# A change to a kernel

A Trainium2 kernel in raw Bass. Each change is traced through the code before it is run; then its result is given, and at the end why.

## The inputs

The reference program's inputs, by name, type and shape:

~~~text
L0_attn_x: float32 [8, 256, 256]
L0_attn_qkv_w: float32 [768, 256]
L0_attn_qkv_norm_w: float32 [256]
L0_attn_proj_w: float32 [256, 256]
L0_attn_proj_norm_w: float32 [256]
L0_attn_norm_w: float32 [256]
L0_attn_s: float32 [16]
L0_ffn_gate_w: float32 [256, 64]
L0_ffn_bias: float32 [64]
L0_ffn_w_gate: float32 [64, 256, 96]
L0_ffn_w_up: float32 [64, 256, 96]
L0_ffn_w_down: float32 [64, 96, 256]
L0_ffn_ws_gate: float32 [256, 96]
L0_ffn_ws_up: float32 [256, 96]
L0_ffn_ws_down: float32 [96, 256]
L0_c: float32 [8, 256]
L0_wmod: float32 [256, 1536]
~~~

## The kernel

This version passes the check below. Parts that the changes do not touch are left out, as marked.

~~~python
from contextlib import ExitStack
import concourse.bass as bass
from concourse import mybir
ALU = mybir.AluOpType
ACT = mybir.ActivationFunctionType
F32 = mybir.dt.float32
BF16 = mybir.dt.bfloat16
U32 = mybir.dt.uint32
AX_X = mybir.AxisListType.X
RADD = bass.bass_isa.ReduceOp.add
P = 128
B, N, C = 8, 256, 256
HEADS, HD = 16, 16
T = 128
NT = N // T
KC = C // P
HPJ = HEADS // KC
E, TOPK, F = 64, 6, 96
G, KG = 8, 4
EG = E // G
# ... lines 21 to 29 stand in the diff
EPS_O = 1e-6
ROUTE_SCALE = 2.5
# ... lines 32 to 35 left out
def spread(ap, at, n):
    dims = [list(d) for d in ap.ap]
    dims.insert(at, [0, n])
    return bass.AP(ap.tensor, ap.offset, dims)
def seen(eng, sem, count):
    if isinstance(count, int) and count <= 0:
        return
    eng.wait_ge(sem, count)
def adaln_attention_moe(nc, x, qkv_w, qkv_norm_w, proj_w, proj_norm_w, norm_w, s, gate_w, bias,
                        w_gate, w_up, w_down, ws_gate, ws_up, ws_down, c, wmod, out):
    with ExitStack() as ctx:
        def sb(name, shape, dt=F32):
            return ctx.enter_context(nc.sbuf_tensor(name, shape, dt))
# ... lines 49 to 55 stand in the diff
        ones_bf = sb("ones_bf", [P, P], BF16)
        half_exp = sb("half_exp", [P, 2, 2])
        diff = sb("diff", [P, T])
# ... lines 59 to 65 stand in the diff
        s_part = sb("s_part", [P, KC])
        neg_s = sb("neg_s", [P, HEADS])
# ... lines 68 to 77 left out
        gate_sb = sb("gate_sb", [P, KC, E])
        ws_gu = sb("ws_gu", [P, KC, 2, F])
        ws_d = sb("ws_d", [F, C])
        bias_row = sb("bias_row", [P, E])
        row_base = sb("row_base", [P, E])
# ... lines 83 to 96 left out
        gb_all = sb("gb_all", [P, B, C])
# ... lines 98 to 100 left out
        ve1 = sb("ve1", [P, NT])
        rstd1 = sb("rstd1", [P, NT])
# ... lines 103 to 115 left out
        scm = sb("scm", [P, 4, KC, 2, T])
# ... lines 117 to 124 left out
        ve2 = sb("ve2", [P, NT])
        rstd2 = sb("rstd2", [P, NT])
        z2 = sb("z2", [P, NT, C])
        h2s = sb("h2s", [P, NT, C])
        h2row = [sb(f"h2row{i}", [P, NT, ROWW]) for i in range(2)]
        h2T = sb("h2T", [P, KC, N])
        pre = sb("pre", [P, B * NT, C])
        r_exp = sb("r_exp", [P, NT, E])
        r_den = sb("r_den", [P, NT, E])
        r_sig = sb("r_sig", [P, NT, E])
        r_sc = sb("r_sc", [P, NT, E])
# ... lines 136 to 141 left out
        e_val = sb("e_val", [P, NT, E])
        e_best = sb("e_best", [P, NT, 8])
        e_rep = sb("e_rep", [P, NT, E])
        sel = sb("sel", [P, NT, E])
        sel_bf = sb("sel_bf", [P, NT, E], BF16)
        carry = sb("carry", [P, NT, E], BF16)
        w_raw = sb("w_raw", [P, NT, E])
        w_sum = sb("w_sum", [P, NT])
        w_rec = sb("w_rec", [P, NT])
# ... lines 151 to 159 stand in the diff
        sh_g = sb("sh_g", [P, NT, C])
        eg = sb("eg", [P, RING, 2, KC, F])
# ... lines 162 to 169 stand in the diff
        e_gu = [s_gu[:, 0:P], s_gu[:, P:N]]
        e_h = [s_h[:, 0:P], s_h[:, P:N]]
        e_out = [oT[:, i].rearrange("p j t -> p (j t)") for i in range(NBUF)]
# ... lines 173 to 182 stand in the diff
        ps_s = ctx.enter_context(nc.psum_tensor("ps_s", [P, 4, 512], F32))
        ps_o = ctx.enter_context(nc.psum_tensor("ps_o", [P, 512], F32))
# ... lines 185 to 188 left out
        e_gups = [ps_s[:, i, 0:2 * P] for i in range(NBUF)]
# ... lines 190 to 193 left out
        shared_step
        slot_step
# ... lines 196 to 203 stand in the diff
        ln1_step ln1_ve ln1_rstd z1_ready xt_done mod_cur_ready hT_ready hsq_ready
        q_done q_taken k_done k_taken v_done v_taken kt_done rr_a rr2_ready a16_ready
# ... lines 206 to 208 left out
        ln2_step ln2_ve ln2_rstd z2_ready h2_mul h2_ready h2t_done h2T_ready
        lg_done lg_exp r1               selbf_ready
           w_ready carry_ready
# ... lines 212 to 218 stand in the diff
        x_t = x.rearrange("b (i p) c -> b p i c", p=P)
        out_t = out.rearrange("b (i p) c -> (b i) p c", p=P)
        wg_v = w_gate.rearrange("(r e) (p k) f -> r p e k f", e=2, k=KC)
# ... lines 222 to 228 stand in the diff
            with eng.Fori(0, (B - 4) // 2) as i:
                step(2 * i + 3, 1, i + 1, i + 1)
# ... lines 231 to 234 left out
        def pair_steps(eng, step):
            step(-1, 0, -1)
            step(0, 0, 0)
            with eng.Fori(0, (PAIRS - 2) // RING) as i:
                for m in range(1, 1 + RING):
                    step(RING * i + m, i, m)
            step(PAIRS - 1, 0, PAIRS - 1)
            step(PAIRS, 0, PAIRS)
        def turn(i, m, n):
            return RING // n * i + m // n
        def before(v, start):
            return isinstance(v, int) and v < start
        def at_end(v, end):
            return isinstance(v, int) and v >= end
        @block.sync
        def _(sp):
            sp.dma_start(c_sb[:], c).then_inc(S["ld_c"], 16)
            sp.dma_start(s_row[:], spread(s, 0, P)).then_inc(S["ld_small"], 16)
            for j in range(KC):
                for a in range(HPJ):
                    sp.dma_start(s_part[HD * a:HD * a + HD, j:j + 1], spread(s[HPJ * j + a:HPJ * j + a + 1], 0, HD)
                                 ).then_inc(S["ld_small"], 16)
            sp.dma_start(xa[:], x_t[0]).then_inc(S["ld_xa"], 16)
            sp.dma_start(gate_sb[:], gate_w.rearrange("(k p) e -> p k e", p=P)).then_inc(S["ld_gate"], 16)
            sp.dma_start(ws_gu[:, :, 0], ws_gate.rearrange("(k p) f -> p k f", p=P)).then_inc(S["ld_shared"], 16)
# ... lines 260 to 277 stand in the diff
                if not at_end(s, B - 1):
                    sp.wait_ge(S["z1_ready"], s + 1)
                    sp.dma_start(xa[:], x_t[s + 1]).then_inc(S["ld_xa"], 16)
                seen(sp, S["h2_ready"], s - 1)
                sp.dma_start(mod_b[par][:].rearrange("p a c -> p (a c)"),
# ... lines 283 to 289 stand in the diff
            for par in range(2):
                sp.wait_ge(S[f"st_rows{par}"], 16 * B // 2 * NT * TOPK)
            for q in range(NBUF):
                sp.dma_start(xr[q], rows_v[q]).then_inc(S[f"ld_xr{q}"], 16)
            def load_rows(q, buf):
# ... lines 295 to 317 stand in the diff
        def _(pool):
            g = nc.gpsimd
            last_row = g.to_reg(ROWS - 1)
            g.memset(zeros, 0.0).then_inc(S["c_zero"], 1)
            g.memset(ident[:], 0.0)
            g.memset(upper[:], 1.0)
# ... lines 324 to 330 stand in the diff
            g.memset(stat_w[:], 1.0)
# ... lines 332 to 337 stand in the diff
                   allow_small_or_imprecise_dtypes=True).then_inc(S["c_fill"], 1)
            pool.wait_ge(S["c_fill"], 1)
            g.affine_select(out=ident[:], in_=ident[:], pattern=[[-1, P]], compare_op=ALU.not_equal, fill=1.0,
                            base=0, channel_multiplier=1)
            g.affine_select(out=upper[:], in_=upper[:], pattern=[[1, P]], compare_op=ALU.is_ge, fill=0.0,
                            base=-1, channel_multiplier=-1)
            hb = head_block[:].rearrange("p (g e) -> p g e", e=HD)
            g.affine_select(out=hb, in_=hb, pattern=[[-HD, HPJ], [0, HD]], compare_op=ALU.is_ge, fill=0.0,
                            base=0, channel_multiplier=1).then_inc(S["c_shape"], 1)
            pool.wait_ge(S["c_shape"], 1)
            g.affine_select(out=hb, in_=hb, pattern=[[HD, HPJ], [0, HD]], compare_op=ALU.is_ge, fill=0.0,
                            base=HD - 1, channel_multiplier=-1).then_inc(S["c_shape"], 1)
# ... lines 350 to 353 left out
            g.affine_select(out=dv, in_=dv, pattern=[[0, HEADS], [1, T]], compare_op=ALU.is_ge, fill=0.0,
                            base=0, channel_multiplier=-1).then_inc(S["c_decay"], 1)
            def power(out_, in_, which, ready, done, n):
                pool.wait_ge(S[ready], n)
                g.tensor_tensor(out_, in_, half_exp[:, which], ALU.pow).then_inc(S[done], 1)
            def settle(at):
                return g.tensor_tensor(pool_pad[:, at:at + 1], half_exp[:, 0, 0:1], half_exp[:, 0, 0:1], ALU.add)
            def dispatch(b, par, tile):
                if tile == 0:
                    pool.wait_ge(S["slots_ready"], b + 1)
                    pool.wait_ge(S["w_ready"], b + 1)
                    pool.wait_ge(S["h2_ready"], b + 1)
                    settle(par)
                for j in range(TOPK):
                    g.indirect_dma_start(
                        out=rows_dram, out_offset=bass.IndirectOffsetOnAxis(ap=slot_ix[par][:, tile, j:j + 1], axis=0),
# ... lines 370 to 388 stand in the diff
                    pool.wait_ge(S["h2_mul"], s)
                    seen(pool, S["h2t_done"], s - 2)
                    seen(pool, S[f"st_rows{1 - par}"], 16 * NT * TOPK * hp)
                    g.tensor_tensor(h2row[1 - par][:, :, 0:C], h2s[:], spread(mod_b[1 - par][:, 1], 1, NT),
                                    ALU.add).then_inc(S["h2_ready"], 1)
            pool.wait_ge(S["ln1_ve"], 1)
            g.tensor_tensor(rstd1[:], ve1[:], half_exp[:, 0], ALU.pow).then_inc(S["ln1_rstd"], 1)
            pool.wait_ge(S["st_zero"], 16)
            pool.wait_ge(S["c_lam"], 1)
# ... lines 398 to 437 stand in the diff
            a.dma_start(qkv_raw, qkv_w.rearrange("(a p) c -> p a c", p=P)).then_inc(S["ld_qkvw"], 16)
            a.dma_start(proj_raw, proj_w.rearrange("(a p) c -> p a c", p=P)).then_inc(S["ld_projw"], 16)
# ... lines 440 to 443 left out
            a.dma_start(bias_row[:], spread(bias, 0, P)).then_inc(S["ld_norms"], 16)
            def copy(out_, in_, scale=1.0):
                return a.activation(out_, in_, ACT.Copy, scale=scale)
# ... lines 447 to 455 left out
            def norm1_out(b, par):
                act.wait_ge(S["xt_done"], b + 1)
                act.wait_ge(S["mod_cur_ready"], b + 1)
                seen(act, S["v_done"], b)
                seen(act, S["kt_done"], b)
                for j in range(KC):
                    last = a.activation(hT[:, j], ps_a[:, N * j:N * j + N], ACT.Identity,
                                        scale=mod_cur[par][:, 2 + j:3 + j], bias=mod_cur[par][:, j:j + 1])
                last.then_inc(S["hT_ready"], 1)
                for j in range(KC):
                    last = a.activation(hsq[:, j], ps_a[:, N * j:N * j + N], ACT.Square,
                                        scale=mod_cur[par][:, 2 + j:3 + j], bias=mod_cur[par][:, j:j + 1])
                last.then_inc(S["hsq_ready"], 1)
# ... lines 469 to 474 stand in the diff
                    copy(qT[:].rearrange("p j t -> p (j t)"), ps_a[:]).then_inc(S["q_taken"], 1)
                    act.wait_ge(S["k_done"], s + 1)
                    for i in range(2):
                        last = copy(k_eo[i][:].rearrange("p j t -> p (j t)"), ps_b[:], even_odd[:, i:i + 1])
# ... lines 479 to 481 left out
                    copy(v_full[:], ps_c[:, 0:C], rr2[:, 0:1])
                    for tile in range(NT):
                        vv = ps_c[:, C * tile:C * tile + C].rearrange("p (a q d) -> p a q d", q=2, d=HD)
                        for i in range(2):
                            last = copy(v_eo[i][:, tile, :, i], vv[:, :, i], rr2[:, tile:tile + 1])
                    last.then_inc(S["v_taken"], 1)
                if has_prev:
                    act.wait_ge(S["h2t_done"], s)
                    copy(h2T[:].rearrange("p j t -> p (j t)"), ps_a[:]).then_inc(S["h2T_ready"], 1)
                if cur:
                    act.wait_ge(S["pv1"], s + 1)
                    copy(oT[:].rearrange("p i j t -> p (i j t)"), ps_o[:])
                    a.activation(osq[:].rearrange("p i j t -> p (i j t)"), ps_o[:], ACT.Square).then_inc(S["o_taken"], 1)
                if has_prev:
                    act.wait_ge(S["lg_done"], s)
                    seen(act, S["r1"], s - 1)
                    a.activation(r_exp[:].rearrange("p i e -> p (i e)"), ps_b[:, 0:NT * E], ACT.Exp,
                                 scale=-1.0).then_inc(S["lg_exp"], 1)
                if not at_end(s, B - 1):
                    norm1_out(s + 1, 1 - par)
                if has_prev:
                    act.wait_ge(S["gu_done"], s)
                    seen(act, S["sg1"], s - 1)
                    a.activation(s_exp[:], ps_c[0:F, 0:N], ACT.Tanh, scale=0.5).then_inc(S["sg_exp"], 1)
# ... lines 506 to 509 left out
            def pair_step(q, i, m):
                if not before(q, 0) and not at_end(q, PAIRS):
                    act.wait_ge(S["gup"], q + 1)
                    a.activation(e_exp[m % NBUF], e_gups[m % NBUF][0:F, 0:P], ACT.Tanh,
                                 scale=0.5).then_inc(S["ge_exp"], 1)
                if not before(q, 1):
# ... lines 516 to 535 stand in the diff
            dve.wait_ge(S["m_exp"], 1)
            v.tensor_scalar(c_sig[:], c_sig[:], 1.0, None, ALU.add).then_inc(S["prologue_step"], 1)
# ... lines 538 to 542 left out
            v.tensor_reduce(abs_sum[:, 0:1], qkv_raw, mybir.AxisListType.XY, ALU.add, apply_absolute_value=True)
            dve.wait_ge(S["ld_projw"], 16)
            v.tensor_reduce(abs_sum[:, 1:2], proj_raw, mybir.AxisListType.XY, ALU.add,
# ... lines 546 to 556 left out
            v.tensor_scalar(even_odd[:, 0:1], part_bit[:], -1.0 / HD, 1.0, ALU.mult, ALU.add)
            v.tensor_tensor(q_scale[:, 0], norm_cols[:, 1], norm_cols[:, 1], ALU.mult).then_inc(S["prologue_step"], 1)
            dve.wait_ge(S["prologue_step"], 4)
            v.tensor_scalar(stat_w[:, :, 1], q_scale[:, 0], EPS_F, None, ALU.add)
# ... lines 561 to 572 left out
            v.tensor_scalar(proj_raw, proj_raw, w_inv[:, 1:2], MAGIC, ALU.mult, ALU.add).then_inc(S["prologue_step"], 1)
# ... lines 574 to 584 left out
            v.tensor_scalar(mc[:, 2 * B:4 * B], ps_o[:, 64 + 2 * B:64 + 4 * B], 1.0, None, ALU.add).then_inc(S["m_cols"], 1)
# ... lines 586 to 606 left out
            def settle():
                v.memset(pad[:], 0.0)
            def norm_stats(b, x_, bn, mv, ve, pre_):
# ... lines 610 to 618 left out
                v.tensor_scalar(ve[:], mv[:, :, 1], EPS_LN, None, ALU.add).then_inc(S[pre_ + "_ve"], 1)
# ... lines 620 to 632 left out
            def rms(b, par):
                dve.wait_ge(S["kt_done"], b + 1)
                v.tensor_scalar(rr_t[:], ps_a[:, C:C + NT], 1.0 / C, EPS_F, ALU.mult, ALU.add).then_inc(S["rr_a"], 1)
# ... lines 636 to 645 left out
            def state_block(b):
                dve.wait_ge(S["kv_done"], b + 1)
                seen(dve, S["pv1"], b)
                v.tensor_tensor(state[:], ps_b[:, 0:KC * P].rearrange("p (j m) -> p j m", j=KC),
                                spread(head_block[:], 1, KC), ALU.mult).then_inc(S["state_ready"], 1)
            def out_norms(b, par):
# ... lines 652 to 656 left out
                v.tensor_scalar(fin[:, 2], fin[:, 1], EPS_F * EPS_O, None, ALU.add).then_inc(S["factor_step"], 1)
# ... lines 658 to 661 left out
            def residual(b, par, hb):
# ... lines 663 to 671 left out
                v.tensor_tensor(x2[par][:], attn[:], xres[:], ALU.add).then_inc(S["x2_ready"], 1)
# ... lines 673 to 682 left out
            def router_scores(b):
                dve.wait_ge(S["lg_exp"], b + 1)
                v.tensor_scalar(r_den[:], r_exp[:], 1.0, None, ALU.add).then_inc(S["r1"], 1)
# ... lines 686 to 688 left out
                v.tensor_tensor(r_sc[:], r_sig[:], spread(bias_row[:], 1, NT), ALU.add).then_inc(S["route"], 1)
# ... lines 690 to 695 left out
            def router_choice(b, par):
                dve.wait_ge(S["route"], ROUTE_STEPS * b + 3)
                v.tensor_tensor(g_sum[:, :, 0:G], g_top[:, :, 0].rearrange("p (i g) -> p i g", i=NT),
                                g_top[:, :, 1].rearrange("p (i g) -> p i g", i=NT), ALU.add).then_inc(S["route"], 1)
# ... lines 700 to 714 left out
                v.tensor_scalar(g_pen[:], g_pick[:], -OUT, OUT, ALU.mult, ALU.add).then_inc(S["route"], 1)
                dve.wait_ge(S["route"], ROUTE_STEPS * b + 9)
                r4 = r_sc[:].rearrange("p i (g e) -> p i g e", g=G)
                v.tensor_tensor(e_val[:].rearrange("p i (g e) -> p i g e", g=G), r4, spread(g_pen[:], 3, EG),
                                ALU.add).then_inc(S["route"], 1)
                dve.wait_ge(S["route"], ROUTE_STEPS * b + 10)
                settle()
# ... lines 722 to 725 left out
                v.memset(e_best[:, :, TOPK:8], OUT).then_inc(S["route"], 1)
                dve.wait_ge(S["route"], ROUTE_STEPS * b + 12)
                settle()
# ... lines 729 to 732 left out
                v.scalar_tensor_tensor(out=sel[:].rearrange("p i (g e) -> p i g e", g=G),
                                       in0=e_rep[:].rearrange("p i (g e) -> p i g e", g=G), scalar=1.5 * OUT,
                                       in1=spread(g_pick[:], 3, EG), op0=ALU.is_lt, op1=ALU.mult
                                       ).then_inc(S["route"], 1)
                dve.wait_ge(S["route"], ROUTE_STEPS * b + 14)
                seen(dve, S["pos_done"], b)
                v.tensor_copy(sel_bf[:], sel[:]).then_inc(S["selbf_ready"], 1)
                v.tensor_tensor(w_raw[:], sel[:], r_sig[:], ALU.mult).then_inc(S["route"], 1)
                dve.wait_ge(S["selbf_ready"], b + 1)
                v.tensor_tensor(carry[:, 1], carry[:, 0], sel_bf[:, 0], ALU.add).then_inc(S["carry_ready"], 1)
                dve.wait_ge(S["route"], ROUTE_STEPS * b + 15)
                v.tensor_reduce(w_sum[:], w_raw[:], AX_X, ALU.add).then_inc(S["route"], 1)
                dve.wait_ge(S["route"], ROUTE_STEPS * b + 16)
                v.reciprocal(w_rec[:], w_sum[:]).then_inc(S["route"], 1)
# ... lines 747 to 753 stand in the diff
                dve.wait_ge(S["sg_exp"], b + 1)
                v.scalar_tensor_tensor(out=s_gu[:], in0=s_exp[:], scalar=1.0, in1=ps_c[0:F, 0:N], op0=ALU.add,
                                       op1=ALU.mult).then_inc(S["sg1"], 1)
                dve.wait_ge(S["sg1"], b + 1)
                v.scalar_tensor_tensor(out=s_h[:], in0=s_gu[:], scalar=0.5, in1=ps_c[0:F, N:2 * N], op0=ALU.mult,
                                       op1=ALU.mult).then_inc(S["sh_ready"], 1)
            def shared_out(b, par):
                dve.wait_ge(S["dn_done"], b + 1)
                dve.wait_ge(S["ld_gb"], 16)
                v.tensor_tensor(sh_g[:], ps_b[:].rearrange("p (i c) -> p i c", i=NT), spread(gb_all[:, b], 1, NT),
                                ALU.mult).then_inc(S["sh_gated"], 1)
                dve.wait_ge(S["sh_gated"], b + 1)
                v.tensor_tensor(pre[:, bass.ds(NT * b, NT)], sh_g[:], x2[par][:], ALU.add).then_inc(S["pre_ready"], 1)
            def slots(b, par):
                dve.wait_ge(S["pos_done"], b + 1)
                pos = ps_o[:, E:E + NT * E].rearrange("p (i e) -> p i e", i=NT)
                v.scalar_tensor_tensor(out=keep[:], in0=pos, scalar=float(CAP), in1=sel[:], op0=ALU.is_lt,
                                       op1=ALU.mult)
                v.tensor_tensor(row_key[:], spread(row_base[:], 1, NT), pos, ALU.subtract).then_inc(S["slot_step"], 1)
                v.tensor_tensor(carry[:, 0], carry[:, 1], sel_bf[:, 1], ALU.add)
                dve.wait_ge(S["slot_step"], 3 * b + 1)
                v.tensor_tensor(key[:], keep[:], row_key[:], ALU.mult).then_inc(S["slot_step"], 1)
# ... lines 776 to 786 stand in the diff
                has_prev = not before(s, 1) and not at_end(s, B + 1)
                has_two = not before(s, 2)
# ... lines 789 to 794 left out
                if not before(s, 3):
# ... lines 796 to 798 left out
                if cur:
# ... lines 800 to 802 left out
                if cur:
                    mask(s, 0)
                if cur:
# ... lines 806 to 810 left out
                if has_prev:
                    seen(dve, S["h2_mul"], s - 1)
                    norm_apply(s - 1, x2[1 - par], mv2, rstd2, z2, "ln2", "z2_ready")
# ... lines 814 to 823 left out
            dve.wait_ge(S["st_zero"], 16)
            token_steps(dve, step)
            slots(B - 1, 1)
            def pair_step(q, i, m):
                if not at_end(q, PAIRS - 1):
                    n = (m + 1) % NBUF
                    dve.wait_ge(S["xtp"], q + 2)
                    seen(dve, S["gup"], q)
                    v.tensor_copy(xt[n].rearrange("p k r -> p (k r)"), e_xt[n]).then_inc(S["xt_taken"], 1)
                if not before(q, 0) and not at_end(q, PAIRS):
                    n = m % NBUF
                    dve.wait_ge(S["ge_exp"], q + 1)
                    v.scalar_tensor_tensor(out=e_gu[n], in0=e_exp[n], scalar=1.0, in1=e_gups[n][0:F, 0:P],
                                           op0=ALU.add, op1=ALU.mult).then_inc(S["silu_step"], 1)
# ... lines 838 to 840 left out
                if not at_end(q, PAIRS - 1):
                    n = (m + 1) % NBUF
                    seen(dve, S["e_evac"], q)
# ... lines 844 to 872 stand in the diff
            pe.wait_ge(S["m_silu"], 1)
# ... lines 874 to 888 left out
            def norm1_transpose(b):
                pe.wait_ge(S["z1_ready"], b + 1)
                seen(pe, S["h2T_ready"], b - 1)
                seen(pe, S["rr_a"], b)
                seen(pe, S["klam_ready"], b)
                for j in range(KC):
                    for i in range(NT):
                        last = mm.transpose(ps_a[:, N * j + T * i:N * j + T * i + T], z1[:, i, P * j:P * j + P], ident[:])
# ... lines 897 to 1038 left out
            def step(s, par, h, hp):
                cur, nxt = not at_end(s, B), not at_end(s, B - 1)
# ... lines 1041 to 1056 left out
                if cur:
# ... lines 1058 to 1060 left out
                if cur:
# ... lines 1062 to 1072 left out
            def pair_step(q, i, m):
                if not at_end(q, PAIRS - 1):
                    n = (m + 1) % NBUF
                    pe.wait_ge(S[f"ld_xr{n}"], 16 * (turn(i, m + 1, NBUF) + 1))
                    seen(pe, S["xt_taken"], q)
                    for k in range(KC):
                        last = mm.transpose(e_xt[n][:, P * k:P * k + P], xr[n][:, k:C:KC], ident[:])
                    last.then_inc(S["xtp"], 1)
# ... lines 1081 to 1087 stand in the diff
                                col = P * g_ + SLOTS * half
                                last = mm.matmul(e_gups[n][0:F, col:col + SLOTS], w[:, slot, half, k],
# ... lines 1090 to 1092 left out
                if not before(q, 1):
                    n, slot = (m - 1) % NBUF, (m - 1) % RING
                    pe.wait_ge(S["gh_ready"], q)
                    for half in range(2):
                        last = mm.matmul(e_dn[n][SLOTS * half:SLOTS * half + SLOTS, :],
                                         e_h[n][:, SLOTS * half:SLOTS * half + SLOTS],
                                         ed[:, slot, half], start=True, stop=True)
                    last.then_inc(S["dnp"], 1)
# ... lines 1101 to 1104 left out
def kernel(**inputs):
# ... lines 1106 to 1110 left out
    for name in _INS:
        a = np.ascontiguousarray(inputs[name])
        arrays[f"in_{name}"] = a
        args.append(nc.dram_tensor(f"in_{name}", a.shape, mybir.dt.from_np(a.dtype), kind="ExternalInput").ap())
# ... lines 1115 to 1118 left out
~~~

## The check

Each version is built for the chip and then run in the instruction-level simulator with its race detector on. The run must end, and the outputs must be finite and agree with the reference within bounds. A version can fail by a data race, a semaphore race, a deadlock, NaN or inf, wrong values, a read of memory that it has not written, or a refusal by the build. The simulator fills memory that was never written with NaN and refuses most reads of bytes that still belong to an earlier tile.

## Change 1, to the kernel above

~~~diff
--- before.py
+++ after.py
@@ -21,9 +21,13 @@
 CAP = 2 * (256 * TOPK // E)
 SLOTS = 64
 ROWS = E * SLOTS
-ROWW = C + E
+KEYS = C + E
+TKEY = KEYS + 8
+ROWW = 336
+YROWS = B * N * TOPK
 PAIRS = E // 2
 RING = 10
+YBUF = 4
 NBUF = 2
 EPS_F = 1.1920928955078125e-07
 EPS_LN = 1e-5
@@ -49,7 +53,7 @@
         def sem(name):
             return ctx.enter_context(nc.semaphore(name))
         rows_dram = nc.dram_tensor("rows_dram", [ROWS, ROWW], F32, kind="Internal").ap()
-        eout_dram = nc.dram_tensor("eout_dram", [ROWS, C], F32, kind="Internal").ap()
+        y_dram = nc.dram_tensor("y_dram", [YROWS, C], F32, kind="Internal").ap()
         mod_dram = nc.dram_tensor("mod_dram", [B, 4 * C], F32, kind="Internal").ap()
         ident = sb("ident", [P, P])
         upper = sb("upper", [P, P], BF16)
@@ -59,7 +63,9 @@
         t_left = sb("t_left", [P, 1])
         part_ix = sb("part_ix", [P, 1], U32)
         part_bit = sb("part_bit", [P, 1], U32)
-        zero_row = sb("zero_row", [P, C])
+        y_zeros = sb("y_zeros", [P, 1024])
+        slot_key = sb("slot_key", [P, PAIRS])
+        token_key = sb("token_key", [P, B * NT])
         trow = sb("trow", [P, T])
         decay = sb("decay", [P, 4, KC, 2, T])
         s_row = sb("s_row", [P, HEADS])
@@ -151,9 +157,7 @@
         keep = sb("keep", [P, NT, E])
         row_key = sb("row_key", [P, NT, E])
         key = sb("key", [P, NT, E])
-        key_top = sb("key_top", [P, NT, 8])
         slot_ix = [sb(f"slot_ix{i}", [P, NT, 8], U32) for i in range(2)]
-        slot_all = sb("slot_all", [P, B * NT, 8], U32)
         s_exp = sb("s_exp", [F, N])
         s_gu = sb("s_gu", [F, N])
         s_h = sb("s_h", [F, N])
@@ -162,8 +166,13 @@
         eu = sb("eu", [P, RING, 2, KC, F])
         ed = sb("ed", [F, RING, 2, C])
         pad = sb("pad", [P, 1])
-        pool_pad = sb("pool_pad", [P, 4])
+        pool_pad = sb("pool_pad", [P, 5])
         wcol = [sb(f"wcol{i}", [P, 1]) for i in range(NBUF)]
+        larger = sb("larger", [P, 8])
+        rank = [sb(f"rank{i}", [P, 1]) for i in range(NBUF)]
+        y_base = [sb(f"y_base{i}", [P, 1]) for i in range(NBUF)]
+        y_pos = sb("y_pos", [P, 1])
+        y_row = [sb(f"y_row{i}", [P, 1], U32) for i in range(NBUF)]
         xr = [h2row[0][:, 0], h2row[1][:, 0]]
         xt = [attn[:, i].rearrange("p (k r) -> p k r", k=KC) for i in range(NBUF)]
         e_exp = [s_exp[:, 0:P], s_exp[:, P:N]]
@@ -173,10 +182,8 @@
         qkv_raw = eg[:, 0:4].rearrange("p a b k f -> p (a b k f)")[:, 0:6 * C].rearrange("p (a c) -> p a c", a=6)
         proj_raw = eg[:, 4:6].rearrange("p a b k f -> p (a b k f)")[:, 0:2 * C].rearrange("p (a c) -> p a c", a=2)
         wmod_sb = eu[:, 0:8].rearrange("p a b k f -> p (a b k f)").rearrange("p (k n) -> p k n", k=2)
-        zeros = scm[:, 0:2].rearrange("p r j q t -> p (r j q t)")
-        gath = [g for g in (
-            eg[:, 0:4].rearrange("p a b k f -> p (a b k f)").rearrange("p (j c) -> p j c", j=TOPK),
-            eg[:, 4:8].rearrange("p a b k f -> p (a b k f)").rearrange("p (j c) -> p j c", j=TOPK))]
+        zeros = scm[:].rearrange("p r j q t -> p (r j q t)")[:, 0:4 * ROWW]
+        y_in = [w[:, 4 * i:4 * i + 4].rearrange("p a b k f -> p (a b k f)") for w in (eg, eu) for i in range(2)]
         ysum = [z1[:, i] for i in range(2)]
         ygb = [h2s[:, i] for i in range(2)]
         yout = [z2[:, i] for i in range(2)]
@@ -196,8 +203,8 @@
         factor_step
         route
         ld_small ld_norms ld_c ld_wmod ld_qkvw ld_projw ld_gate ld_shared ld_xa ld_xres ld_modb0 ld_modb1 ld_gb
-        ld_first pairs_landed ld_xr0 ld_xr1 st_mod st_zero st_rows0 st_rows1 st_eout0 st_eout1
-        st_gath0 st_gath1 st_y0 st_y1
+        e_free st_fill ld_y0 ld_y1 ld_y2 ld_y3 y_taken ld_xr0 ld_xr1 st_mod st_zero st_rows0 st_rows1 st_put0 st_put1
+        st_y0 st_y1
         c_zero c_fill c_shape c_neg c_decay0 c_decay c_lam   c_misc
         q_abs q_all     q_tern q_tp q_sc q_w
         m_exp   m_silu m_tp m_ct m_mm m_cols m_rows0    m_rows
@@ -212,7 +219,7 @@
         gu_done sg_exp sg1   sh_ready dn_done sh_gated pre_ready
         pos_done    slots_ready
         xtp xt_taken wcol_ready gup ge_exp    gh_ready dnp e_evac
-        y_ix y_settled y_zero y_sum y_gb y_out
+        settled put_step put_pos put_row rank_step y_sum y_gb y_out
         """.split() + [f"ld_slot{i}" for i in range(RING)]
         S = {n: sem(n) for n in names}
         block = ctx.enter_context(nc.Block())
@@ -222,7 +229,8 @@
         wu_v = w_up.rearrange("(r e) (p k) f -> r p e k f", e=2, k=KC)
         wd_v = w_down.rearrange("(r e) f c -> r f e c", e=2)
         rows_v = rows_dram.rearrange("(r p) c -> r p c", p=P)
-        eout_v = eout_dram.rearrange("(r p) c -> r p c", p=P)
+        fill_v = y_dram.rearrange("(b p r) c -> b p (r c)", b=B, p=P).rearrange("b p (a n) -> b p a n", n=1024)
+        y_v = y_dram.rearrange("(t p j) c -> t p (j c)", p=P, j=TOPK)
         def token_steps(eng, step):
             for s in range(3):
                 step(s, s % 2, s // 2, max(s - 1, 0) // 2)
@@ -260,18 +268,18 @@
             sp.dma_start(ws_gu[:, :, 1], ws_up.rearrange("(k p) f -> p k f", p=P)).then_inc(S["ld_shared"], 16)
             sp.dma_start(ws_d[:], ws_down).then_inc(S["ld_shared"], 16)
             sp.wait_ge(S["c_zero"], 1)
-            sp.dma_start(rows_dram.rearrange("(p r) c -> p (r c)", p=P).rearrange("p (a n) -> p a n", n=1024),
-                         spread(zeros, 1, ROWS // P * ROWW // 1024)).then_inc(S["st_zero"], 16)
+            sp.dma_start(rows_dram.rearrange("(p r) c -> p (r c)", p=P).rearrange("p (a n) -> p a n", n=4 * ROWW),
+                         spread(zeros, 1, ROWS // P // 4)).then_inc(S["st_zero"], 16)
             sp.wait_ge(S["m_rows"], 1)
             sp.dma_start(mod_dram, mod_rows[:]).then_inc(S["st_mod"], 16)
             sp.wait_ge(S["st_mod"], 16)
             sp.dma_start(gb_all[:], spread(mod_dram[:, 3 * C:4 * C], 0, P)).then_inc(S["ld_gb"], 16)
             sp.wait_ge(S["q_tp"], 1)
             sp.wait_ge(S["m_mm"], 1)
-            def load_pair(p):
-                sp.dma_start(eg[:, p], wg_v[p]).then_inc(S["ld_first"], 16)
-                sp.dma_start(eu[:, p], wu_v[p]).then_inc(S["ld_first"], 16)
-                sp.dma_start(ed[:, p], wd_v[p]).then_inc(S["ld_first"], 16)
+            def load_pair(p, slot):
+                sp.dma_start(eg[:, slot], wg_v[p]).then_inc(S[f"ld_slot{slot}"], 16)
+                sp.dma_start(eu[:, slot], wu_v[p]).then_inc(S[f"ld_slot{slot}"], 16)
+                sp.dma_start(ed[:, slot], wd_v[p]).then_inc(S[f"ld_slot{slot}"], 16)
             def step(s, par, h, hp):
                 if at_end(s, B):
                     return
@@ -283,7 +291,7 @@
                              spread(mod_dram[s, 0:3 * C], 0, P)).then_inc(S[f"ld_modb{par}"], 16)
                 if before(s, 3):
                     for p in range(RING * s // 3, RING * (s + 1) // 3):
-                        load_pair(p)
+                        load_pair(p, p)
                 seen(sp, S["x2_ready"], s)
                 sp.dma_start(xres[:], x_t[s]).then_inc(S["ld_xres"], 16)
             token_steps(sp, step)
@@ -295,23 +303,37 @@
                 sp.wait_ge(S["xtp"], q - NBUF + 1)
                 sp.wait_ge(S["wcol_ready"], q - NBUF + 1)
                 sp.dma_start(xr[buf], rows_v[q]).then_inc(S[f"ld_xr{buf}"], 16)
-            def store_rows(q, buf):
-                sp.wait_ge(S["e_evac"], q + 1)
-                sp.dma_start(eout_v[q], e_out[buf]).then_inc(S[f"st_eout{buf}"], 16)
-            load_rows(NBUF, 0)
-            TURNS = PAIRS // NBUF - 2
+            def load_ahead(q, slot):
+                sp.wait_ge(S["dnp"], q - LAG + 1)
+                load_pair(q + (RING - LAG), slot)
+            LAG = 4
+            for q in range(NBUF, LAG):
+                load_rows(q, q % NBUF)
+            TURNS = (PAIRS - RING) // RING
             with sp.Fori(0, TURNS) as i:
-                for u in range(NBUF):
-                    load_rows(NBUF * i + (u + NBUF + 1), (1 + u) % NBUF)
-                    store_rows(NBUF * i + u, u)
-            for q in range(NBUF * TURNS + NBUF + 1, PAIRS):
+                for m in range(LAG, LAG + RING):
+                    load_rows(RING * i + m, m % NBUF)
+                    load_ahead(RING * i + m, m - LAG)
+            for q in range(RING * TURNS + LAG, PAIRS):
                 load_rows(q, q % NBUF)
-            for q in range(NBUF * TURNS, PAIRS):
-                store_rows(q, q % NBUF)
-            with sp.Fori(0, B) as b:
-                for i in range(NT):
-                    sp.wait_ge(S["y_out"], NT * b + (i + 1))
-                    sp.dma_start(out_t[NT * b + i], yout[i]).then_inc(S[f"st_y{i}"], 16)
+                if q + RING - LAG < PAIRS:
+                    load_ahead(q, (q - LAG) % RING)
+            for n in range(NBUF):
+                sp.wait_ge(S[f"st_put{n}"], 16 * PAIRS // NBUF)
+            def load_y(t, buf):
+                sp.dma_start(y_in[buf], y_v[t]).then_inc(S[f"ld_y{buf}"], 16)
+            def store_out(t, i):
+                sp.wait_ge(S["y_out"], t + 1)
+                sp.dma_start(out_t[t], yout[i]).then_inc(S[f"st_y{i}"], 16)
+            for t in range(YBUF):
+                load_y(t, t)
+            with sp.Fori(0, B * NT // YBUF - 1) as i:
+                for m in range(YBUF):
+                    sp.wait_ge(S["y_sum"], YBUF * i + (m + 1))
+                    load_y(YBUF * i + (m + YBUF), m)
+                    store_out(YBUF * i + m, m % NT)
+            for t in range(B * NT - YBUF, B * NT):
+                store_out(t, t % NT)
             for i in range(NT):
                 sp.wait_ge(S[f"st_y{i}"], 16 * B + 16)
         @block.gpsimd
@@ -324,7 +346,7 @@
             g.memset(head_block[:], 1.0)
             g.memset(half_exp[:, 0], -0.5)
             g.memset(half_exp[:, 1], 0.5)
-            g.memset(zero_row[:], 0.0)
+            g.memset(y_zeros[:], 0.0)
             for i in range(2):
                 g.memset(v_eo[i][:], 0.0)
             g.memset(carry[:], 0.0)
@@ -332,6 +354,12 @@
             g.iota(part_ix[:], pattern=[[0, 1]], base=0, channel_multiplier=1)
             g.iota(t_left[:], pattern=[[0, 1]], base=T, channel_multiplier=-1, allow_small_or_imprecise_dtypes=True)
             g.iota(trow[:], pattern=[[1, T]], base=0, channel_multiplier=0, allow_small_or_imprecise_dtypes=True)
+            g.iota(slot_key[:], pattern=[[-P, PAIRS]], base=ROWS, channel_multiplier=-1,
+                   allow_small_or_imprecise_dtypes=True)
+            g.iota(token_key[:], pattern=[[-P * TOPK, B * NT]], base=YROWS, channel_multiplier=-TOPK,
+                   allow_small_or_imprecise_dtypes=True)
+            for i in range(2):
+                g.memset(h2row[i][:, :, TKEY:ROWW], 0.0)
             g.iota(row_base[:], pattern=[[-SLOTS, E]], base=ROWS, channel_multiplier=0,
                    allow_small_or_imprecise_dtypes=True)
             g.iota(diff[:], pattern=[[1, T]], base=0, channel_multiplier=-1,
@@ -370,19 +398,20 @@
                         in_=h2row[par][:, tile, :], in_offset=None, bounds_check=last_row,
                         oob_is_err=False).then_inc(S[f"st_rows{par}"], 16)
             def step(s, par, h, hp):
+                if not at_end(s, B - 1):
+                    power(rstd1[:], ve1[:], 0, "ln1_ve", "ln1_rstd", s + 2)
                 if not before(s, 1) and not at_end(s, B + 1):
                     power(fac[:], fin[:, 4], 1, "f5", "f_ready", s)
+                if not before(s, 3):
+                    dispatch(s - 3, 1 - par, 0)
+                    dispatch(s - 3, 1 - par, 1)
+                if not before(s, 1) and not at_end(s, B + 1):
+                    power(rstd2[:], ve2[:], 0, "ln2_ve", "ln2_rstd", s)
                 if not at_end(s, B):
                     pool.wait_ge(S["q_taken"], s + 1)
                     seen(pool, S["pv1"], s)
                     g.tensor_tensor(q_lam[:], qT[:, :, T:2 * T], lam_q[:], ALU.mult).then_inc(S["qlam_ready"], 1)
-                if not before(s, 3):
-                    dispatch(s - 3, 1 - par, 0)
-                    dispatch(s - 3, 1 - par, 1)
-                if not at_end(s, B - 1):
-                    power(rstd1[:], ve1[:], 0, "ln1_ve", "ln1_rstd", s + 2)
                 if not before(s, 1) and not at_end(s, B + 1):
-                    power(rstd2[:], ve2[:], 0, "ln2_ve", "ln2_rstd", s)
                     pool.wait_ge(S["z2_ready"], s)
                     pool.wait_ge(S[f"ld_modb{1 - par}"], 16 * (hp + 1))
                     g.tensor_tensor(h2s[:], z2[:], spread(mod_b[1 - par][:, 2], 1, NT), ALU.mult).then_inc(S["h2_mul"], 1)
@@ -398,40 +427,45 @@
             token_steps(pool, step)
             for tile in range(NT):
                 dispatch(B - 1, 1, tile)
-            def load_pair(p, slot):
-                pool.wait_ge(S["dnp"], p - RING + 1)
-                g.dma_start(eg[:, slot], wg_v[p]).then_inc(S[f"ld_slot{slot}"], 16)
-                g.dma_start(eu[:, slot], wu_v[p]).then_inc(S[f"ld_slot{slot}"], 16)
-                g.dma_start(ed[:, slot], wd_v[p]).then_inc(S[f"ld_slot{slot}"], 16)
-            def landed(slot, count):
-                pool.wait_ge(S[f"ld_slot{slot}"], 48 * count)
-                pool.sem_inc(S["pairs_landed"], 1)
-            pool.wait_ge(S["ld_first"], 48 * RING)
-            pool.sem_inc(S["pairs_landed"], RING)
-            with pool.Fori(1, PAIRS // RING) as i:
-                for slot in range(RING):
-                    load_pair(RING * i + slot, slot)
-                    if slot:
-                        landed(slot - 1, i)
-                landed(RING - 1, i)
-            for p in range(PAIRS // RING * RING, PAIRS):
-                load_pair(p, p % RING)
-            for p in range(PAIRS // RING * RING, PAIRS):
-                landed(p % RING, p // RING)
-            for i in range(NBUF):
-                pool.wait_ge(S[f"st_eout{i}"], 16 * (len(range(i, PAIRS, NBUF)) + 1))
-            pool.sem_inc(S["y_settled"], 1)
+            last_y = g.to_reg(YROWS - 1)
+            pool.wait_ge(S["st_fill"], 16 * B)
+            def put(q, i, n, last_n):
+                pool.wait_ge(S["put_row"], q + 1)
+                g.tensor_tensor(y_pos[:], rank[n][:], y_base[n][:], ALU.add).then_inc(S["put_pos"], 1)
+                pool.wait_ge(S["put_pos"], q + 1)
+                settle(3)
+                g.tensor_copy(y_row[n][:], y_pos[:]).then_inc(S["put_step"], 1)
+                pool.wait_ge(S["e_evac"], q + 1)
+                pool.wait_ge(S["put_step"], q + 1)
+                settle(2)
+                g.indirect_dma_start(out=y_dram, out_offset=bass.IndirectOffsetOnAxis(ap=y_row[n][:, 0:1], axis=0),
+                                     in_=e_out[n], in_offset=None, bounds_check=last_y,
+                                     oob_is_err=False).then_inc(S[f"st_put{n}"], 16)
+                if last_n is not None:
+                    pool.wait_ge(S[f"st_put{1 - n}"], last_n)
+                    pool.sem_inc(S["e_free"], 1)
+            put(0, 0, 0, None)
+            with pool.Fori(0, (PAIRS - 2) // NBUF) as i:
+                put(NBUF * i + 1, i, 1, 16 * i + 16)
+                put(NBUF * i + 2, i, 0, 16 * i + 16)
+            put(PAIRS - 1, 0, 1, None)
+            def gate(t, b, i):
+                pool.wait_ge(S["y_sum"], t + 1)
+                pool.wait_ge(S["settled"], 2 * t + 1)
+                settle(4).then_inc(S["settled"], 1)
+                g.tensor_tensor(ygb[i], ysum[i], gb_all[:, b], ALU.mult).then_inc(S["y_gb"], 1)
+                pool.wait_ge(S["y_gb"], t + (NT + 1))
+                pool.wait_ge(S[f"st_y{i}"], 16 * b + 16)
+                pool.wait_ge(S["settled"], 2 * t + 2)
+                settle(4).then_inc(S["settled"], 1)
+                g.tensor_tensor(yout[i], ygb[i], pre[:, t], ALU.add).then_inc(S["y_out"], 1)
+            for i in range(NT):
+                pool.sem_inc(S[f"st_y{i}"], 16)
+            pool.sem_inc(S["settled"], 1)
+            pool.sem_inc(S["y_gb"], NT)
             with pool.Fori(0, B) as b:
                 for i in range(NT):
-                    pool.wait_ge(S["y_settled"], NT * b + (i + 1))
-                    pool.wait_ge(S["y_zero"], NT * b + (i + 1))
-                    pool.wait_ge(S["y_ix"], NT * b + (i + 1))
-                    settle(2).then_inc(S["y_settled"], 1)
-                    for j in range(TOPK):
-                        g.indirect_dma_start(
-                            out=gath[i][:, j], out_offset=None, in_=eout_dram,
-                            in_offset=bass.IndirectOffsetOnAxis(ap=slot_ix[i][:, 0, j:j + 1], axis=0),
-                            bounds_check=last_row, oob_is_err=False).then_inc(S[f"st_gath{i}"], 16)
+                    gate(NT * b + i, b, i)
         @block.scalar
         def _(act):
             a = nc.scalar
@@ -469,6 +503,8 @@
             def step(s, par, h, hp):
                 has_prev = not before(s, 1) and not at_end(s, B + 1)
                 cur = not at_end(s, B)
+                if cur:
+                    a.dma_start(fill_v[s], spread(y_zeros[:], 1, N * TOPK * C // P // 1024)).then_inc(S["st_fill"], 16)
                 if cur:
                     act.wait_ge(S["q_done"], s + 1)
                     seen(act, S["qlam_ready"], s)
@@ -516,20 +552,10 @@
                     n = (m - 1) % NBUF
                     act.wait_ge(S["dnp"], q)
                     act.wait_ge(S["wcol_ready"], q)
-                    seen(act, S[f"st_eout{n}"], 16 * (turn(i, m - 1, NBUF) + 1))
+                    act.wait_ge(S["e_free"], q)
                     copy(e_out[n], e_dn[n], wcol[n][:, 0:1]).then_inc(S["e_evac"], 1)
-            for n in range(NBUF):
-                act.sem_inc(S[f"st_eout{n}"], 16)
+            act.sem_inc(S["e_free"], NBUF)
             pair_steps(act, pair_step)
-            def clear(i):
-                copy(gath[i], spread(zero_row[:], 1, TOPK)).then_inc(S["y_zero"], 1)
-            act.wait_ge(S["dnp"], PAIRS)
-            for i in range(NT):
-                clear(i)
-            with act.Fori(0, B - 1) as b:
-                for i in range(NT):
-                    act.wait_ge(S["y_sum"], NT * b + (i + 1))
-                    clear(i)
         @block.vector
         def _(dve):
             v = nc.vector
@@ -747,7 +773,7 @@
                 dve.wait_ge(S["route"], ROUTE_STEPS * b + 17)
                 dve.wait_ge(S["h2_ready"], b + 1)
                 for i in range(NT):
-                    last = v.tensor_scalar(h2row[par][:, i, C:ROWW], w_raw[:, i], w_rec[:, i:i + 1], ROUTE_SCALE,
+                    last = v.tensor_scalar(h2row[par][:, i, C:KEYS], w_raw[:, i], w_rec[:, i:i + 1], ROUTE_SCALE,
                                            ALU.mult, ALU.mult)
                 last.then_inc(S["w_ready"], 1)
             def shared(b):
@@ -776,11 +802,11 @@
                 dve.wait_ge(S["slot_step"], 3 * b + 2)
                 settle()
                 for i in range(NT):
-                    last = v.max(key_top[:, i], key[:, i])
+                    last = v.max(h2row[par][:, i, KEYS:TKEY], key[:, i])
                 last.then_inc(S["slot_step"], 1)
                 dve.wait_ge(S["slot_step"], 3 * b + 3)
-                v.tensor_scalar(slot_all[:, bass.ds(NT * b, NT)], key_top[:], -1.0, float(ROWS), ALU.mult, ALU.add)
-                v.tensor_scalar(slot_ix[par][:], key_top[:], -1.0, float(ROWS), ALU.mult,
+                v.tensor_copy(h2row[par][:, :, TKEY], token_key[:, bass.ds(NT * b, NT)])
+                v.tensor_scalar(slot_ix[par][:], h2row[par][:, :, KEYS:TKEY], -1.0, float(ROWS), ALU.mult,
                                 ALU.add).then_inc(S["slots_ready"], 1)
             def step(s, par, h, hp):
                 cur, nxt = not at_end(s, B), not at_end(s, B - 1)
@@ -844,29 +870,20 @@
                     for half in range(2):
                         rows = slice(SLOTS * half, SLOTS * half + SLOTS)
                         e = 2 * q + (2 + half)
-                        last = v.tensor_copy(wcol[n][rows], xr[n][rows, bass.ds(C + e, 1)])
-                    last.then_inc(S["wcol_ready"], 1)
+                        v.tensor_copy(wcol[n][rows], xr[n][rows, bass.ds(C + e, 1)])
+                    seen(dve, S["put_pos"], q)
+                    v.tensor_tensor(larger[:], xr[n][:, KEYS:TKEY], spread(slot_key[:, q + 1], 1, 8), ALU.is_gt)
+                    v.tensor_scalar(y_base[n][:], xr[n][:, TKEY:TKEY + 1], -1.0, float(YROWS), ALU.mult,
+                                    ALU.add).then_inc(S["wcol_ready"], 1)
+                    dve.wait_ge(S["wcol_ready"], q + 2)
+                    v.tensor_reduce(rank[n][:], larger[:], AX_X, ALU.add).then_inc(S["put_row"], 1)
             pair_steps(dve, pair_step)
-            def indices(t, i):
-                v.tensor_copy(slot_ix[i][:, 0:1], slot_all[:, bass.ds(t, 1)]).then_inc(S["y_ix"], 1)
-            def combine(b, i):
-                t = NT * b + i
-                dve.wait_ge(S[f"st_gath{i}"], 16 * TOPK * (b + 1))
-                v.tensor_reduce(ysum[i], gath[i].rearrange("p j c -> p c j"), AX_X, ALU.add).then_inc(S["y_sum"], 1)
-                dve.wait_ge(S["y_sum"], t + 1)
-                v.tensor_tensor(ygb[i], ysum[i], gb_all[:, b], ALU.mult).then_inc(S["y_gb"], 1)
-                dve.wait_ge(S["y_gb"], t + 1)
-                dve.wait_ge(S[f"st_y{i}"], 16 * b + 16)
-                v.tensor_tensor(yout[i], ygb[i], pre[:, t], ALU.add).then_inc(S["y_out"], 1)
-            for i in range(NT):
-                dve.sem_inc(S[f"st_y{i}"], 16)
-                indices(i, i)
-            with dve.Fori(0, B - 1) as b:
-                for i in range(NT):
-                    combine(b, i)
-                    indices(NT * b + (NT + i), i)
-            for i in range(NT):
-                combine(B - 1, i)
+            with dve.Fori(0, B * NT // YBUF) as i:
+                for m in range(YBUF):
+                    dve.wait_ge(S[f"ld_y{m}"], 16 * i + 16)
+                    dve.wait_ge(S["y_gb"], YBUF * i + (m + 1))
+                    v.tensor_reduce(ysum[m % NT], y_in[m].rearrange("p (j c) -> p c j", c=C), AX_X,
+                                    ALU.add).then_inc(S["y_sum"], 1)
         @block.tensor
         def _(pe):
             mm = nc.tensor
@@ -1081,7 +1098,7 @@
                 if not before(q, 0) and not at_end(q, PAIRS):
                     n, slot = m % NBUF, m % RING
                     pe.wait_ge(S["xt_taken"], q + 1)
-                    pe.wait_ge(S["pairs_landed"], q + 1)
+                    pe.wait_ge(S[f"ld_slot{slot}"], 48 * (turn(i, m, RING) + 1))
                     for g_, w in enumerate((eg, eu)):
                         for half in range(2):
                             for k in range(KC):
~~~

### Trace

1. Hunks in diff order.
- Constants: `ROWW` 320 → 336, `KEYS`=320, `TKEY`=328, `YROWS`=12288, `YBUF`=4.
- `y_dram` replaces `eout_dram`.
- Buffers: `y_zeros`, `slot_key`, `token_key`, `larger`, `rank`, `y_base`, `y_pos`, `y_row` come in; `zero_row`, `key_top`, `slot_all` go; `pool_pad` is 5 wide; `zeros` and `y_in` are new views.
- Semaphores: `e_free`, `st_fill`, `ld_y*`, `st_put*`, `settled`, `put_*` come in.
- SP: new zero fill, weight ring loads, row loads, `load_y`, `store_out`.
- Pool: new fills, a reordered token step, `put`, `gate`.
- ACT: eight fills of `y_dram`; evacuation gated by `e_free`.
- DVE: keys go into `h2row`; ranks; the final reduce.
- PE: waits `ld_slot`.

2. Shapes. `scm` has 4·2·2·128 = 2048 floats and `zeros` takes 1344. Each partition of `rows_dram` holds 32·336 = 10752 = 8·1344, and `ROWS // P // 4` = 8. For `fill_v`, 12288/(8·128) = 12 rows, 3072 floats = 3·1024, and the spread count is 393216/128/1024 = 3. A `y_in` view is 4·2·2·96 = 1536 = 6·256. All match.

3. Do the computed row numbers agree? A kept key is 4096−64e−pos. Row p of pair q is slot 128q+p, and `slot_key` gives 4096−128q−p, the same number. `larger` counts greater keys, so a token's kept experts get ranks 0, 1, up to 5, all different. `token_key` is 12288−6(128t+p), so `y_base` is 6(128t+p), as `y_v` "(t p j)" reads it. An empty row has zero keys; the smallest `slot_key` is 1, so its rank is 0, its base 12288, above `last_y` 12287, and it is dropped. Values stay below 2^24, exact in fp32. Dropped experts leave the filled zeros.

4. Is every column of a dispatched row written? 0:256 by Pool, 256:320 by the weights, 320:328 by `v.max`, 328 by the copy, 329:336 by the memset in the prologue, which lies before `c_fill`. `slots_ready` sits on the last DVE op after the copy, and `dispatch` waits `slots_ready` b+1. Complete.

5. Can `v.max` overwrite a row that dispatch b−2 still sends? The weights of b waited `h2_ready` b+1. Pool's increment for it came after `st_rows` reached 192·(b//2), which counts dispatch b−2. `v.max` follows on the same DVE queue. Closed, also for `slot_ix`.

6. Is `y_zeros` ready for ACT's first fill? Step 0's `q_done` needs `hT` of batch 0, so `norm1_out(0)` must run before the step loop. It waits `xt_done`, whose transposes read `ident`, shaped by Pool after `c_fill`. PE's own wait on that constant is in left-out lines, needed by the unchanged transposes. Eight fills give 128, and Pool waits `16 * B` before any put.

7. Weight ring. Steps 0 to 2 load pairs 0–2, 3–5, 6–9. `load_ahead(4,0)` waits `dnp` 1 and loads pair 10 over pair 0. Middle: q=14 waits `dnp` 11 and loads pair 20 over pair 10. `TURNS` is 2, so q=4..23 loads 10..29; then q=24, 25 load 30, 31 into slots 0, 1. PE for q=10 (i=0, m=10) waits `ld_slot0` 96; for q=31, turn is 3, so `ld_slot1` 192, from pairs 1, 11, 21, 31. Only one pair's three loads are in flight per slot, and the total is waited.

8. Row loads. q=2, 3, then 4..23, then 24..31, each once. Each waits `xtp` and `wcol_ready` q−1, that is pair q−2. `wcol_ready` is now on the `y_base` op, the last DVE read of `xr`; the later reduce reads `larger`. `load_ahead` needs the down product of pair q−4, which PE posts after the transposes of pair q−2, whose rows are already in.

9. `put` and `e_free`. ACT adds 2. Evacuating pair 2 (step 3) needs 3, which Pool posts in put(1) after `st_put0` ≥ 16, so put 0 has left `e_out[0]`. Put(2) waits `st_put1` ≥ 16. Last loop trip i=14: put(29) waits 240 on `st_put0`, put(30) waits 240 on `st_put1`. Total 2+30 = 32, what step 32 asks. Pool's first increment follows `e_evac` 2, hence ACT's own increment: no unordered pair of increments.

10. Small buffers. DVE overwrites `rank[n]`, `y_base[n]` of pair q+1 after `put_pos` ≥ q, the read of pair q−1. It reads `larger` only after `wcol_ready` q+2. The Trainium skill warns that DVE's DRAIN does not make such a read safe, nor Pool queue order where a different Q7 core wrote the partitions; here waits on `wcol_ready`, `put_pos` and `put_step` stand between. `y_row[n]` is rewritten after put(q−1) waited for pair q−2's scatter.

11. Can DVE's wait for `put_pos` q form a cycle? It needs put(q−2) finished: `e_evac` q−1 and the scatter of q−3, both earlier, and `put_row` q from DVE step q−2. PE step q's down product needs `gh_ready` q, posted in an earlier DVE step. No cycle.

12. Two scatters into `y_dram` are in flight together. Their rows are distinct by step 3, and each has its own semaphore. SP waits 256 on both before `load_y`, which also implies `dnp` 32, so `eg` and `eu` are free.

13. Tail. `y_gb` starts at 2: reduce t=0, 1 pass; t=2 needs 3, gate 0's multiply. Gate t waits `y_gb` t+3 for its own product. `settled` starts at 1: waits 1, 2, then 3, 4; at t=15, 31 and 32. `st_y` starts at 16 and gate b waits 16b+16, store b−1. SP loads t+4 after `y_sum` t+1; three trips store 0..11, then 12..15; final wait 144. Operands are all in SBUF, legal for Pool.

14. Pool reorder. Now `rstd1`, `fac`, dispatch, `rstd2`, then `q_lam`. Does `ln1_ve` s+2, `slots(s-3)` or `ln2_ve` s depend on `qlam_ready` s+1 or, for `ln1_ve`, on `f_ready`? `slots` reads `ps_o`, which attention of step s reuses, and DVE places it before `mask(s, 0)`; ACT takes `h2T` before `pv1`. These fit the new order. The PE and DVE lines that decide are left out; no printed line closes a cycle.

15. Space grows by about 3 KiB per partition (`y_zeros` +3072 B, `h2row` +256 B, others small, minus 576 B). The total cannot be formed. Net five more semaphores; that total cannot be formed either.

16. Weighing. No printed fault was found. The riskiest new access is the reuse of `e_out` under the scatter, closed by `pool.wait_ge(S[f"st_put{1 - n}"], last_n)` before `e_free`. What remains is a hang from the reordered Pool step, possible only through unseen lines. The forecast is a pass.

Verdict before the run: it passes the check (chance of passing: 73 in 100).

### Result

The version passed the check.

## Why change 1 passed

A near version failed with a data race:

~~~text
RaceCondition: Single-core race (core 0)
WRITE(y_base0) without proper synchronization with prior op READ(y_base0) which is Pool instruction #186, but this WRITE is only synchronized with Pool instructions through #159.
Prior Instruction I-765 :  PL TensorTensor wait:S[put_row]>=1 out=[dt.float32@y_pos_set:[[1, 128], [1, 1]]] in=[dt.float32@rank0_set:[[1, 128], [1, 1]], dt.float32@y_base0_set:[[1, 128], [1, 1]]] op=AluOpType.add  update:S[put_pos]++1
[cut]
~~~

From that version to this one:

~~~diff
--- before.py
+++ after.py
@@ -167,5 +167,5 @@
         ed = sb("ed", [F, RING, 2, C])
         pad = sb("pad", [P, 1])
-        pool_pad = sb("pool_pad", [P, 4])
+        pool_pad = sb("pool_pad", [P, 5])
         wcol = [sb(f"wcol{i}", [P, 1]) for i in range(NBUF)]
         larger = sb("larger", [P, 8])
@@ -220,5 +220,5 @@
         pos_done    slots_ready
         xtp xt_taken wcol_ready gup ge_exp    gh_ready dnp e_evac
-        put_step put_pos put_row rank_step y_sum y_gb y_out
+        settled put_step put_pos put_row rank_step y_sum y_gb y_out
         """.split() + [f"ld_slot{i}" for i in range(RING)]
         S = {n: sem(n) for n in names}
@@ -452,12 +452,15 @@
             def gate(t, b, i):
                 pool.wait_ge(S["y_sum"], t + 1)
-                settle(2)
+                pool.wait_ge(S["settled"], 2 * t + 1)
+                settle(4).then_inc(S["settled"], 1)
                 g.tensor_tensor(ygb[i], ysum[i], gb_all[:, b], ALU.mult).then_inc(S["y_gb"], 1)
                 pool.wait_ge(S["y_gb"], t + (NT + 1))
                 pool.wait_ge(S[f"st_y{i}"], 16 * b + 16)
-                settle(3)
+                pool.wait_ge(S["settled"], 2 * t + 2)
+                settle(4).then_inc(S["settled"], 1)
                 g.tensor_tensor(yout[i], ygb[i], pre[:, t], ALU.add).then_inc(S["y_out"], 1)
             for i in range(NT):
                 pool.sem_inc(S[f"st_y{i}"], 16)
+            pool.sem_inc(S["settled"], 1)
             pool.sem_inc(S["y_gb"], NT)
             with pool.Fori(0, B) as b:
@@ -869,4 +872,5 @@
                         e = 2 * q + (2 + half)
                         v.tensor_copy(wcol[n][rows], xr[n][rows, bass.ds(C + e, 1)])
+                    seen(dve, S["put_pos"], q)
                     v.tensor_tensor(larger[:], xr[n][:, KEYS:TKEY], spread(slot_key[:, q + 1], 1, 8), ALU.is_gt)
                     v.tensor_scalar(y_base[n][:], xr[n][:, TKEY:TKEY + 1], -1.0, float(YROWS), ALU.mult,
~~~

The weakest place is reuse of the two-deep `y_base` and `rank` buffers. DVE step q fills them for pair q+1, while Pool reads the same buffers for pair q−1 in `g.tensor_tensor(y_pos[:], rank[n][:], y_base[n][:], ALU.add)`. `seen(dve, S["put_pos"], q)` closes it: `put_pos` ≥ q means that add has completed. At q=1 DVE waits for 1 before it writes pair 2's `y_base0`; at q=30 it waits for 30, pair 29's add, before it writes pair 31's.

The near version lacks that line. Its message names the earlier read, I-765, which waits `put_row` ≥ 1 and is therefore put(0)'s add. The id of the writer is cut; likely it is pair 2's `y_base` write. The other waits do not cover it: `load_rows` for pair 2 needs only `xtp` and `wcol_ready`, and `e_evac` ≥ 1 needs no Pool put. Later, `e_evac` ≥ q reaches back through `e_free` ≥ q only to put(q−2), one put short.

The rule, from the message and the code, is that a cross-engine overwrite needs a wait reaching the last reader. The `settled` edits in `gate` answer nothing in this message; their separate effect is not run.

On a chip. No chip run of this version is shown, and a pass in the simulator leaves that open.

The trace in hindsight. Step 10 decided it: it ties the overwrite to `put_pos` ≥ q, "the read of pair q−1", and the near run fails on that access. Step 16 names `e_out` as riskiest; the near run broke at `y_base0` instead. Step 11 rightly finds no cycle from the added wait, though the line posting `gh_ready` is left out. Step 14 rested on left-out PE and DVE lines, including the place of the `slots` call, and step 6 on PE's unprinted constant wait. The pass settles, for the simulator and build, the doubts about a hang after the Pool reorder and about SBUF and semaphore totals in steps 14 and 15.

To carry over. When a change passes small double-buffered values from DVE to Pool, check for each overwrite that some wait counts the Pool read of the value two pairs back. Follow indirect chains to the exact count, since here `e_evac` and `e_free` reach one put too few.
